# A change to a kernel

A Trainium2 kernel in raw Bass. Each change is traced through the code before it is run; then its result is given, and at the end why.

## The inputs

From the reference program:

~~~python
kernel_name = 'mk_sandwich_d1_jaxref_r4_72d827'
_drawn_inputs = setup_inputs
def setup_inputs(seed: int=0):
    np.random.seed(seed)
    _w = jnp.asarray
    def _L0_attn_setup():
        import jax, jax.numpy as jnp
        import numpy as np
        D_MODEL = 256
        NUM_HEADS = 16
        D_H = D_MODEL // NUM_HEADS
        BATCH, SEQ = (4, 512)
        key = jax.random.key(seed)
        kx, kq, kk, kv, ko = jax.random.split(key, 5)
        sigma = (2.0 / (D_MODEL + D_MODEL)) ** 0.5
        def trunc(k):
            return jax.random.truncated_normal(k, -3.0, 3.0, (D_MODEL, D_MODEL), dtype=jnp.float32) * sigma
        return {'x': jax.random.normal(kx, (BATCH, SEQ, D_MODEL), dtype=jnp.float32), 'Wq': trunc(kq), 'Wk': trunc(kk), 'Wv': trunc(kv), 'Wo': trunc(ko)}
    _L0_attn_in = _L0_attn_setup()
    def _L0_ffn_setup():
        import jax, jax.numpy as jnp
        import numpy as np
        ALPHA = 1.702
        LIMIT = 7.0
        TOP_K = 2
        key = jax.random.key(seed)
        ks = jax.random.split(key, 4)
        B, S, H, E, I = (2, 256, 256, 8, 512)
        return {'hidden_states': jax.random.normal(ks[0], (B, S, H), jnp.float32), 'router_weight': jax.random.normal(ks[1], (E, H), jnp.float32), 'router_bias': jnp.zeros((E,), jnp.float32), 'gate_up_proj': jax.random.normal(ks[2], (E, H, 2 * I), jnp.float32) * 0.02, 'gate_up_bias': jnp.zeros((E, 2 * I), jnp.float32), 'down_proj': jax.random.normal(ks[3], (E, I, H), jnp.float32) * 0.02, 'down_bias': jnp.zeros((E, H), jnp.float32)}
    _L0_ffn_in = _L0_ffn_setup()
    _d = {'L0_attn_x': _L0_attn_in['x'], 'L0_attn_Wq': _L0_attn_in['Wq'], 'L0_attn_Wk': _L0_attn_in['Wk'], 'L0_attn_Wv': _L0_attn_in['Wv'], 'L0_attn_Wo': _L0_attn_in['Wo'], 'L0_ffn_router_weight': _L0_ffn_in['router_weight'], 'L0_ffn_router_bias': _L0_ffn_in['router_bias'], 'L0_ffn_gate_up_proj': _L0_ffn_in['gate_up_proj'], 'L0_ffn_gate_up_bias': _L0_ffn_in['gate_up_bias'], 'L0_ffn_down_proj': _L0_ffn_in['down_proj'], 'L0_ffn_down_bias': _L0_ffn_in['down_bias']}
    _x0 = _d['L0_attn_x']
    _d['L0_attn_x'] = jax.random.normal(jax.random.fold_in(jax.random.key(seed), 1), (8, 1024, 256), dtype=_x0.dtype)
    del _x0
    return _d
def setup_inputs(seed=0):
    import zlib
    import numpy as np
    out = dict(_drawn_inputs(seed))
    spreads = {'L0_ffn_router_bias': (0.0, 0.486),
     'L0_ffn_gate_up_bias': (0.0, 0.1),
     'L0_ffn_down_bias': (0.0, 0.1)}
    factors = {}
    for name, (base, spread) in spreads.items():
        noise = np.random.default_rng([zlib.crc32(name.encode()), seed]).standard_normal(out[name].shape)
        drawn = base * np.exp(spread * noise) if base else spread * noise
        out[name] = jnp.asarray(drawn.astype(out[name].dtype))
    for name, factor in factors.items():
        out[name] = (out[name] * factor).astype(out[name].dtype)
    return out
~~~

## The kernel

This version passes the check below. Parts that the changes do not touch are left out, as marked.

~~~python
from contextlib import ExitStack
import concourse.bass as bass
from concourse import mybir
ALU = mybir.AluOpType
ACT = mybir.ActivationFunctionType
AX = mybir.AxisListType
F32 = mybir.dt.float32
BF16 = mybir.dt.bfloat16
I32 = mybir.dt.int32
U32 = mybir.dt.uint32
P = 128
QUAD = 32
B, S, D = 8, 1024, 256
T = B * S
H, DH = 16, 16
KT = D // P
# ... lines 17 to 20 left out
E, I = 8, 512
TOPK = 2
# ... lines 23 to 29 left out
ROW = D + 5
REGION = T + P
TILES = T * TOPK // P + E
DUMMY = E * REGION
SPARE = 12
# ... lines 35 to 48 left out
class Marks:
# ... lines 50 to 54 left out
    def wait(self, engine):
        engine.wait_ge(self.sem, self.start + self.n)
def due(starts, offset, slot):
    return [n for n, start in enumerate(starts) if start + offset == slot]
def attention_layer(nc, x, wq_t, wk_t, wv_t, wo_t, router_t, router_bias, qk_parts, v_aug, o_t, rden, x1, xs, acc, consts, ident_b, after,
                    kept, expert_weights, w_dn_in, biases_in):
    HEADS, QUADS = B * H, B * H // 4
    SETS, AHEAD = 3, 6
    MAXC = [(i, k0, min(HALF, (i + 1) * P - k0)) for i in range(SB) for k0 in range(0, (i + 1) * P, HALF)]
    EXPC = [(j, q0 := max(j * P, bank * HALF), (bank + 1) * HALF - q0)
            for bank in range(2) for j in range(SB) if j * P < (bank + 1) * HALF]
    NM, NE = len(MAXC), len(EXPC)
# ... lines 67 to 70 left out
    DIAGONAL = [c for c, (j, q0, w) in enumerate(EXPC) if q0 == j * P]
    ND = len(DIAGONAL)
    PAIRS, PER = T // 256, 4
    WIDE = 2 * P
    HEAD_SLOTS = NM // 4
    BEGIN = -AHEAD * HEAD_SLOTS
    EARLY = 4
# ... lines 78 to 97 stand in the diff
    with ExitStack() as ctx:
        def sb(name, shape, dt=F32):
            return ctx.enter_context(nc.sbuf_tensor(name, shape, dt))
        def sem(name):
            return ctx.enter_context(nc.semaphore(name))
        space, w_dn, b_dn, b_gu, gate_up_bias, down, down_bias = expert_weights
        w_qk = space[:, 0:1024].rearrange("p (k n) -> p k n", k=KT)
        w_v = space[:, 1024:1536].rearrange("p (k n) -> p k n", k=KT)
        ax = space[:, 1536:2560].rearrange("p (u c d) -> p u c d", u=2, c=2)
        xn = space[:, 2560:3072].rearrange("p (c d) -> p c d", c=2)
        xn_t = space[:, 3072:4096].rearrange("p (u k t) -> p u k t", u=2, k=KT)
# ... lines 109 to 122 left out
        blank = sb("blank", [P, 1024])
# ... lines 124 to 129 left out
        w_o = sb("w_o", [P, KT, D])
        w_r = sb("w_r", [P, KT, E])
        bias_r = sb("bias_r", [P, E])
        o_in = sb("o_in", [P, 2, KT, WIDE])
        den = sb("den", [P, 2, H * WIDE // P])
        rd_in = sb("rd_in", [P, 2, KT, WIDE])
        cx = sb("c_x", [P, 2, 2, D])
        y = sb("c_y", [P, 2, 2, D])
        x1_sb = sb("x1_sb", [P, 2, 2, D])
        h = sb("c_h", [P, 2, 2 * PER, ROW])
        h_t = sb("h_t", [P, KT, WIDE])
# ... lines 141 to 146 left out
        logits = sb("logits", [P, 2, 2 * PER, E])
        top = sb("top", [P, 2, 2 * PER, E])
        top_at = sb("top_at", [P, 2, 2 * PER, E], U32)
        diff = sb("diff", [P, 2 * PER, E])
        ex = sb("ex", [P, 2 * PER, E])
        total = sb("total", [P, 2 * PER])
        rtotal = sb("rtotal", [P, 2 * PER])
        at_f = sb("at_f", [P, 2 * PER, TOPK])
        hot = sb("hot", [P, 2 * PER, TOPK, E])
        sels = {n: sb(f"sel{n}", [P, n + 1, E], BF16) for n in (4, 2 * PER)}
        pos = sb("pos", [P, 2 * PER, E])
        prod = sb("prod", [P, 2 * PER, TOPK, E])
        slot_f = sb("slot_f", [P, 2 * PER * TOPK])
        slot_i = sb("slot_i", [P, 2, 2 * PER * TOPK], I32)
        zero_at = sb("zero_at", [P, E], I32)
        count = sb("count", [P, E])
        above = sb("above", [P, E, T // P])
# ... lines 164 to 190 left out
        o_loads = [sem(f"o_loads{u}") for u in range(2)]
        den_in, rd_out, rd_loads, cx_in = ([sem(f"{n}{u}") for u in range(2)] for n in ("den_in", "rd_out", "rd_loads", "cx_in"))
        c_den, c_on, c_w, c_raw, c_st, c_agg, c_varred, c_negated, c_rooted, c_shifted = (sem("c_" + n) for n in (
            "den", "on", "w", "raw", "st", "agg", "var", "neg", "root", "shift"))
        c_yn, c_x1, c_hn, c_tps, c_ht, c_r, c_lg, c_top, c_ix = (sem("c_" + n) for n in (
            "yn", "x1", "hn", "tps", "ht", "r", "lg", "top", "ix"))
        g_ex_in, g_ex, g_at, g_hot, g_sel, g_k, g_pos, g_base, g_total, g_rtotal, g_row, g_prod, g_slot_f, g_slots = (sem("g_" + n) for n in (
            "ex_in", "ex", "at", "hot", "sel", "k", "pos", "base", "total", "rtotal", "row", "prod", "slot_f", "slots"))
        x1_out = [sem(f"x1_out{u}") for u in range(2)]
        scattered = [sem(f"scattered{u}") for u in range(2)]
        base_set, sel_set, zero_at_ready, zeros_out, chain = (sem("g_" + n) for n in ("base_set", "sel_set", "zero_at", "zeros", "chain"))
# ... lines 202 to 205 left out
        o_v = o_t.rearrange("(b t q) (s z d) (j c) -> b j t z q s d c", b=B, t=KT, s=4, z=2, c=WIDE)[:, :, :, 0]
        den_v = o_t.rearrange("(b q) (s r) (j c n) -> b j r q s c n", b=B, s=4, j=PER, n=H * WIDE // P)[:, :, DH]
        def w_view(bank):
            return bank.rearrange("p (c d) -> p c d", c=2)
        def ring_of(g):
            b, first = GROUPS[g][0] // PER, GROUPS[g][0] % PER * 2
# ... lines 212 to 217 stand in the diff
            def load_heads(quad):
                b, s, u, row = quad // 4, quad % 4, quad % SETS, 0
                for z, often in ((0, 3), (1, 2), (2, 1)):
                    for k in range(often):
                        rows = slice(row, row + DH)
# ... lines 223 to 226 left out
                        row += DH
# ... lines 228 to 231 left out
            for j, w in enumerate((wq_t, wk_t)):
# ... lines 233 to 238 left out
            sp.dma_start(acc[0:P], blank[:, 0:D]).then_inc(acc_zero, 16)
            sp.dma_start(xs[DUMMY:DUMMY + SPARE * P].rearrange("(c p) d -> p c d", p=P),
                         blank[:, 0:ROW].unsqueeze(1).broadcast_to([P, SPARE, ROW])).then_inc(acc_zero, 16)
            for g in SLOTS:
                quad, c = divmod(g, NE)
                for a in due(A_AT, 9, g):
                    u, b, j = a % 2, a // PER, a % PER
# ... lines 246 to 252 left out
                for a in pairs_due(-1, -9, g):
                    if a + 2 < PAIRS:
                        sp.wait_ge(a_xn, a + 1)
                        sp.dma_start(ax[:, a % 2], x_v[a + 2]).then_inc(ax_in[a % 2], 16)
                if g == BEGIN:
                    for u in range(2):
                        sp.wait_ge(qk_out[u], EARLY // 2 * Q_STORES * 16)
                        sp.wait_ge(v_out[u], EARLY // 2 * 16)
                    for early in range(SETS):
# ... lines 262 to 272 stand in the diff
                        sp.wait_ge(c_on, r - 1)
                    for t in range(KT):
                        sp.dma_start(rd_in[:, u, t], rden[r, t * 8:(t + 1) * 8].unsqueeze(1).broadcast_to([8, DH, WIDE])).then_inc(rd_loads[u], 16)
                    if r >= 2:
                        sp.wait_ge(c_x1, r - 1)
                    sp.dma_start(cx[:, u], x_v[r]).then_inc(cx_in[u], 16)
                if 0 < quad and quad + 2 < QUADS and c == 0:
                    for u in range(2):
                        sp.wait_ge(qk_out[u], ((quad + 2) // 4 + 1) * PER // 2 * Q_STORES * 16)
                    sp.wait_ge(e_done, quad * NE * 4)
                    load_heads(quad + 2)
                if 0 <= quad < QUADS and c == 6:
                    sp.wait_ge(o_copied, 2 * quad + 1)
                    sp.dma_start(o_t[quad, :, 0:HALF], ot[:, 0]).then_inc(o_out[0], 16)
                if 0 < quad <= QUADS and c == 2:
                    sp.wait_ge(o_copied, 2 * quad)
                    sp.dma_start(o_t[quad - 1, :, HALF:S], ot[:, 1]).then_inc(o_out[1], 16)
                    if quad + 2 < QUADS:
                        for u in range(2):
                            sp.wait_ge(v_out[u], ((quad + 2) // 4 + 1) * PER // 2 * 16)
                        load_values(quad + 2)
# ... lines 294 to 300 stand in the diff
                        sp.wait_ge(rd_out[u], r // 2 * 16)
                    sp.dma_start(den[:, u], den_v[b, j]).then_inc(den_in[u], 16)
                    if r >= 2:
                        sp.wait_ge(c_w, r - 1)
                    for t in range(KT):
                        sp.dma_start(o_in[:, u, t], o_v[b, j, t]).then_inc(o_loads[u], 16)
                for r in due(C_AT, 9, g):
                    sp.wait_ge(c_x1, r + 1)
                    sp.dma_start(x1_v[r], x1_sb[:, r % 2]).then_inc(x1_out[r % 2], 16)
                if g == NE * 27:
                    for u in range(2):
                        sp.wait_ge(qk_out[u], PAIRS // 2 * Q_STORES * 16)
                        sp.wait_ge(v_out[u], PAIRS // 2 * 16)
                    sp.wait_ge(a_v, PAIRS)
                    for e in range(E):
                        sp.dma_start(w_dn[:, e], down[e].rearrange("(k p) n -> p k n", p=P)).then_inc(w_dn_in, 16)
# ... lines 317 to 328 stand in the diff
            sp.wait_ge(acc_zero, 10 * 16)
            sp.wait_ge(zeros_out, E * 16)
        @block.gpsimd
        def _(pool):
            pool.memset(blank[:], 0.0).then_inc(blank_set, 1)
# ... lines 334 to 342 left out
            for g in SLOTS:
                if 0 <= g < NE * QUADS and g % NE in DIAGONAL:
                    quad, c = divmod(g, NE)
# ... lines 346 to 355 left out
                if part == 2 and 1 <= head <= HEADS:
                    n = head - 1
                    slot = n % (SETS * 4)
                    pool.wait_ge(rows_sb, n + 1)
                    pool.dma_start(qs[ROWS:ROWS_M, slot], mrow[:]).then_inc(rows_in, 16)
                for a in pairs_due(-4, -14, g):
# ... lines 362 to 365 left out
                    pool.tensor_tensor(a_var[:, u], a_mv[:, u, :, 1], consts["eps"][:, 0:2], ALU.add).then_inc(a_varred, 1)
                    pool.tensor_tensor(a_minus[:, u], a_mv[:, u, :, 0], consts["minus"][:, 0:2], ALU.mult).then_inc(a_negated, 1)
                    pool.wait_ge(a_varred, a + 1)
                    pool.tensor_tensor(a_rstd[:, u], a_var[:, u], consts["power"][:, 0:2], ALU.pow).then_inc(a_rooted, 1)
# ... lines 370 to 382 stand in the diff
                            pool.wait_ge(c_yn if k == 0 else c_hn, r - 1)
                        pool.tensor_tensor(c_var[:, k, u], c_mv[:, k, u, :, 1], consts["eps"][:, 0:2], ALU.add).then_inc(c_varred, 1)
                        pool.tensor_tensor(c_minus[:, k, u], c_mv[:, k, u, :, 0], consts["minus"][:, 0:2], ALU.mult).then_inc(c_negated, 1)
                        pool.wait_ge(c_varred, n + 1)
                        pool.tensor_tensor(c_rstd[:, k, u], c_var[:, k, u], consts["power"][:, 0:2], ALU.pow).then_inc(c_rooted, 1)
# ... lines 388 to 394 stand in the diff
                    if r >= 2:
                        pool.wait_ge(x1_out[u], r // 2 * 16)
                        pool.wait_ge(c_hn, r - 1)
                    pool.tensor_tensor(x1_sb[:, u], y[:, u], cx[:, u], ALU.add).then_inc(c_x1, 1)
# ... lines 399 to 402 left out
                for i in due(S_AT, 0, g):
                    n, k = SCATTERS[i]
# ... lines 405 to 407 left out
                    pool.indirect_dma_start(out=xs, out_offset=bass.IndirectOffsetOnAxis(slot_i[:, half, first * TOPK + k:first * TOPK + k + 1], 0),
                                            in_=h[:, half, first + k // TOPK], in_offset=None).then_inc(scattered[half], 16)
        @block.vector
        def _(dve):
# ... lines 412 to 414 left out
            for e in range(E):
                last = dve.memset(base[:, e:e + 1], float(e * REGION))
            last.then_inc(base_set, 1)
            def maximum(m):
# ... lines 419 to 423 left out
                if k0 + w == (i + 1) * P:
                    if m >= RJ:
                        dve.wait_ge(s_cmax, m - RJ + 1)
                    dve.tensor_tensor_reduce(summed[:, m % RJ, 0:w], ps_s[:, m % RS, 0:w], after[:, HALF - w:HALF], 1.0, LOWEST,
                                             ALU.add, ALU.max, dst).then_inc(s_cmax, 1)
# ... lines 429 to 446 left out
            def choose(n, q):
# ... lines 448 to 450 left out
                if q == 0:
                    dve.wait_ge(c_ix, GROUPS[n][-1] + 1)
# ... lines 453 to 456 left out
                    dve.tensor_copy(at_f[:, 0:tiles], top_at[:, half, rows, 0:TOPK]).then_inc(g_at, 1)
                elif q == 1:
# ... lines 459 to 461 left out
                    for k in range(TOPK):
# ... lines 463 to 465 left out
                elif q == 2:
                    dve.wait_ge(g_hot, n + 1)
                    dve.tensor_tensor(sels[tiles][:, 0:tiles], hot[:, 0:tiles, 0], hot[:, 0:tiles, 1], ALU.add).then_inc(g_sel, 1)
            def place(n, q):
                half, first, tiles = ring_of(n)
                rows = slice(first, first + tiles)
                mine = h[:, half, rows]
                b = GROUPS[n][0] // PER
                if q == 0:
                    dve.wait_ge(g_k, n + 1)
                    if n >= 1:
                        dve.wait_ge(g_prod, n)
                    dve.tensor_tensor(pos[:, 0:tiles], ps_w[:, 0:tiles * E].rearrange("p (c e) -> p c e", e=E),
                                      base.unsqueeze(1).broadcast_to([P, tiles, E]), ALU.add).then_inc(g_pos, 1)
                    dve.wait_ge(g_pos, n + 1)
                    dve.tensor_tensor(base, base, ps_w[:, tiles * E:(tiles + 1) * E], ALU.add).then_inc(g_base, 1)
                elif q == 1:
                    for k in range(TOPK):
                        last = dve.tensor_tensor(prod[:, 0:tiles, k], hot[:, 0:tiles, k], pos[:, 0:tiles], ALU.mult)
                    last.then_inc(g_prod, 1)
                    dve.wait_ge(g_ex, n + 1)
                    dve.reduce_sum(total[:, 0:tiles], ex[:, 0:tiles], AX.X).then_inc(g_total, 1)
                elif q == 2:
                    dve.wait_ge(g_prod, n + 1)
                    dve.reduce_sum(slot_f[:, 0:tiles * TOPK], prod[:, 0:tiles].rearrange("p c k e -> p (c k) e"), AX.X).then_inc(g_slot_f, 1)
                    dve.wait_ge(g_total, n + 1)
                    dve.reciprocal(rtotal[:, 0:tiles], total[:, 0:tiles]).then_inc(g_rtotal, 1)
                elif q == 3:
                    dve.tensor_copy(mine[:, :, D + 2:D + 4], at_f[:, 0:tiles])
                    dve.tensor_scalar(mine[:, :, D + 4], consts["place"][:, first:first + tiles], float(b * S), None, ALU.add)
                    dve.wait_ge(g_rtotal, n + 1)
                    dve.tensor_tensor(mine[:, :, D:D + 2], ex[:, 0:tiles, 0:TOPK],
                                      rtotal[:, 0:tiles].unsqueeze(2).broadcast_to([P, tiles, TOPK]), ALU.mult).then_inc(g_row, 1)
                    dve.wait_ge(g_slot_f, n + 1)
                    dve.tensor_copy(slot_i[:, half, first * TOPK:(first + tiles) * TOPK], slot_f[:, 0:tiles * TOPK]).then_inc(g_slots, 1)
            for g in SLOTS:
                for s in range(4):
                    m = (g - BEGIN) * 4 + s
                    if 0 <= m < HEADS * NM + NM and m % NM == ROWS_AT and m >= NM:
                        max_rows(m // NM - 1)
# ... lines 506 to 521 stand in the diff
                            if a >= 1:
                                dve.wait_ge(a_agg, a)
                            for t in range(2):
                                last = dve.bn_stats(a_stats[:, t], ax[:, a % 2, t])
                            last.then_inc(a_st, 1)
                        for r in due(C_AT, 3, g):
# ... lines 528 to 533 left out
                        for r in due(C_AT, 9, g):
                            dve.wait_ge(c_x1, r + 1)
                            if r >= 1:
                                dve.wait_ge(c_agg, MOMENTS.index((r - 1, 1)) + 1)
                            for t in range(2):
                                last = dve.bn_stats(c_stats[:, 1, t], x1_sb[:, r % 2, t])
                            last.then_inc(c_st, 1)
                        for r in due(C_AT, 17, g):
                            half, t = r // PER % 2, r % PER * 2
# ... lines 543 to 545 left out
                            last.then_inc(c_top, 1)
                        for r in due(C_AT, 18, g):
                            half, t = r // PER % 2, r % PER * 2
                            dve.wait_ge(c_top, r + 1)
                            for c in range(t, t + 2):
# ... lines 551 to 565 stand in the diff
                            remainder(a, 1)
                        for a in pairs_due(-5, -15, g):
                            u = a % 2
                            dve.wait_ge(a_st, a + 1)
                            if a >= 2:
                                dve.wait_ge(a_shifted, a - 1)
# ... lines 572 to 579 stand in the diff
                                    dve.wait_ge(c_shifted, MOMENTS.index((r - 2, k)) + 1)
                                for t in range(2):
                                    last = dve.bn_aggr(c_mv[:, k, u, t], c_stats[:, k, t])
                                last.then_inc(c_agg, 1)
                        for r in due(C_AT, 16, g):
                            half, t = r // PER % 2, r % PER * 2
                            dve.wait_ge(c_r, r + 1)
                            dve.tensor_tensor(logits[:, half, t:t + 2], ps_w[:, 0:2 * E].rearrange("p (c e) -> p c e", e=E),
                                              bias_r[:].unsqueeze(1).broadcast_to([P, 2, E]), ALU.add).then_inc(c_lg, 1)
            dve.wait_ge(g_base, len(GROUPS))
            dve.tensor_copy(zero_at[:], base).then_inc(zero_at_ready, 1)
# ... lines 591 to 593 left out
            mark.on(dve.tensor_tensor(above[:], count[:].unsqueeze(2).broadcast_to([P, E, T // P]),
                                      consts["tile_at"][:, 0:T // P].unsqueeze(1).broadcast_to([P, E, T // P]), ALU.is_gt))
# ... lines 596 to 598 left out
            mark.on(dve.tensor_tensor(upto[:], n_tiles[:].unsqueeze(1).broadcast_to([P, E, E]),
                                      consts["not_after"].rearrange("p (e f) -> p e f", f=E), ALU.mult))
            mark.on(dve.tensor_scalar(step[:], n_tiles[:], -float(P), float(REGION), ALU.mult, ALU.add))
# ... lines 602 to 604 left out
            dve.wait_ge(pv_done, QUADS * NE)
# ... lines 606 to 608 left out
            mark.on(dve.tensor_tensor(moved, past, step[:].unsqueeze(1).broadcast_to([P, ENTRIES, E]), ALU.mult))
# ... lines 610 to 613 left out
            mark.on(dve.tensor_tensor(table[:, 0], entry[:, 0], consts["tile_at"], ALU.add))
# ... lines 615 to 617 left out
        def _(act):
            act.preload_act_table(ACT.Exp)
            act.wait_ge(v_ones, 1)
            def exponential(g, s):
                quad, c = divmod(g, NE)
# ... lines 623 to 633 left out
            def head_out(quad, k):
                act.wait_ge(pv_done, quad * NE + (FIRST if k == 0 else NE))
# ... lines 636 to 649 left out
            for g in SLOTS:
                quad, c = divmod(g, NE)
                for s in range(4):
                    if 0 <= g + 1 < NE * QUADS:
# ... lines 654 to 657 left out
                    if s == 1:
                        if 0 <= quad < QUADS and c == FIRST + 1:
                            head_out(quad, 0)
                        if 0 < quad <= QUADS and c == 1:
                            head_out(quad - 1, 1)
                    if s == 2:
                        for a in due(A_AT, 0, g):
# ... lines 665 to 668 left out
                            act.activation(xn_t[:, a % 2], bank.rearrange("p (k t) -> p k t", k=KT), ACT.Copy).then_inc(a_xt, 1)
# ... lines 670 to 696 left out
                        for r in due(C_AT, 1, g):
                            bank = ps_w[:] if r < LATE else ps_s[:, r % 2]
                            act.wait_ge(c_w, r + 1)
                            if r >= 2:
                                act.wait_ge(c_x1, r - 1)
                            act.activation(y[:, r % 2], w_view(bank), ACT.Copy).then_inc(c_raw, 1)
                        for r in due(C_AT, 6, g):
# ... lines 704 to 708 left out
                            last.then_inc(c_yn, 1)
                        for r in due(C_AT, 11, g):
                            u, b = r % 2, r // PER
                            act.wait_ge(c_shifted, MOMENTS.index((r, 1)) + 1)
                            if r % PER == 0 and b >= 2:
                                act.wait_ge(scattered[b % 2], scatters_before(b) * 16)
                            for t in range(2):
                                last = act.activation(h[:, b % 2, r % PER * 2 + t, 0:D], x1_sb[:, u, t], ACT.Identity,
                                                      bias=c_shift[:, 1, u, t:t + 1], scale=c_rstd[:, 1, u, t:t + 1])
                            last.then_inc(c_hn, 1)
                        for r in due(C_AT, 14, g):
                            bank = ps_w[:] if r < LATE else ps_e[:, r % 2]
                            act.wait_ge(c_tps, r + 1)
                            if r >= 1:
                                act.wait_ge(c_r, r)
                            act.activation(h_t[:], bank.rearrange("p (k t) -> p k t", k=KT), ACT.Copy).then_inc(c_ht, 1)
                        for n in groups_due(20, 20, g):
                            tiles = len(GROUPS[n]) * 2
                            act.wait_ge(g_ex_in, n + 1)
# ... lines 728 to 733 stand in the diff
            def bank_free():
                if used:
                    pe.wait_ge(*used[-1])
            def max_scores(m):
                head, c = divmod(m, NM)
                i, k0, w = MAXC[c]
                slot = head % (SETS * 4)
# ... lines 741 to 746 left out
                pe.matmul(ps_s[:, m % RS, 0:w], qs[0:ROWS, slot, i * P:(i + 1) * P], ks[0:ROWS, slot, k0:k0 + w],
# ... lines 748 to 752 left out
            def exp_scores(g, s):
                quad, c = divmod(g, NE)
                slot = quad % SETS * 4 + s
# ... lines 756 to 761 left out
                pe.matmul(ps_e[:, n % RE, 0:w], ks[0:ROWS_M, slot, j * P:(j + 1) * P], qs[0:ROWS_M, slot, q0:q0 + w],
                          start=True, stop=True).then_inc(e_scores, 1)
            def weigh(g):
                quad, c = divmod(g, NE)
# ... lines 766 to 776 left out
                for s in range(4):
                    last = pe.matmul(ps_o[s * QUAD:(s + 1) * QUAD, at:at + w], vs[:, u, j, s], pw[:, (g * 4 + s) % RP, 0:w],
                                     start=(j == 0), stop=(c + 1 in (FIRST, NE)))
                last.then_inc(pv_done, 1)
            def turn_over(a):
# ... lines 782 to 786 left out
                for k in range(KT):
# ... lines 788 to 790 left out
            def q_or_k(a, m, steps):
# ... lines 792 to 803 left out
                for step in steps:
                    w, k = divmod(step, KT)
                    last = pe.matmul(bank[:, w * WIDE:(w + 1) * WIDE], w_qk[:, k, (2 * m + w) * P:(2 * m + w + 1) * P], xn_t[:, u, k],
                                     start=(k == 0), stop=(k == KT - 1))
                if steps[-1] == 3:
                    last.then_inc(a_qk, 1)
            def values(a, t):
# ... lines 811 to 817 left out
                for k in range(KT):
                    last = pe.matmul(bank[:, t * D:(t + 1) * D], xn_t[:, a % 2, k, t * P:(t + 1) * P], w_v[:, k],
                                     start=(k == 0), stop=(k == KT - 1))
                if t == 1:
                    last.then_inc(a_v, 1)
            def project(r, t):
                u = r % 2
                if t == 1:
                    bank = ps_w if r < LATE else ps_s[:, u]
                elif r < LATE:
# ... lines 828 to 830 left out
                else:
                    bank = ps_s[:, u]
                    if r == LATE:
                        pe.wait_ge(s_cmax, HEADS * NM)
                    elif r >= LATE + 2:
# ... lines 836 to 838 left out
                if t == 0:
                    pe.wait_ge(c_on, r + 1)
                for k in range(KT):
                    last = pe.matmul(bank[:, t * D:(t + 1) * D], o_in[:, u, k, t * P:(t + 1) * P], w_o[:, k],
                                     start=(k == 0), stop=(k == KT - 1))
                if t == 1:
                    last.then_inc(c_w, 1)
            def turn_rows(r):
                if r < LATE:
# ... lines 848 to 850 left out
                else:
                    bank = ps_e[:, r % 2]
                    if r == LATE:
                        pe.wait_ge(e_done, NE * QUADS * 4)
                    elif r >= LATE + 2:
                        pe.wait_ge(c_ht, r - 1)
                pe.wait_ge(c_hn, r + 1)
                b, t0 = r // PER, r % PER * 2
                for k in range(KT):
# ... lines 860 to 863 left out
            def route(r, t):
# ... lines 865 to 868 left out
                for k in range(KT):
                    last = pe.matmul(ps_w[:, t * E:(t + 1) * E], h_t[:, k, t * P:(t + 1) * P], w_r[:, k],
                                     start=(k == 0), stop=(k == KT - 1))
                if t == 1:
                    last.then_inc(c_r, 1)
            def rank(n):
                tiles = len(GROUPS[n]) * 2
                sel = sels[tiles]
                bank_free()
                used.append((g_base, n + 1))
                pe.wait_ge(g_sel, n + 1)
                pe.matmul(ps_w[:, 0:(tiles + 1) * E], consts["before_b"], sel[:, 0:tiles + 1].rearrange("p c e -> p (c e)"), start=True, stop=False)
                for f in range(tiles):
                    last = pe.matmul(ps_w[:, (f + 1) * E:(tiles + 1) * E].rearrange("p (c e) -> p c e", e=E), consts["ones_b"],
                                     sel[:, f:f + 1].broadcast_to([P, tiles - f, E]), start=False, stop=(f == tiles - 1))
                last.then_inc(g_k, 1)
            for g in SLOTS:
# ... lines 886 to 890 left out
                for s in range(4):
                    m = (g - BEGIN) * 4 + s
                    if 0 <= m < HEADS * NM:
                        max_scores(m)
                    if NM <= m < HEADS * NM + NM and m % NM == ROWS_AT:
                        max_rows(m // NM - 1)
# ... lines 897 to 903 stand in the diff
                    if s == 1:
                        for a in due(A_AT, 0, g):
                            turn_over(a)
                        for a in due(A_AT, 1, g):
# ... lines 908 to 916 left out
                        for r in due(C_AT, 0, g):
                            project(r, 0)
                        for r in due(C_AT, 1, g):
                            project(r, 1)
                        for r in due(C_AT, 14, g):
# ... lines 922 to 927 stand in the diff
                        for r in due(C_AT, 15, g):
                            route(r, 0)
                if 0 < g <= NE * QUADS:
                    weigh(g - 1)
def expert_stage(nc, xs, acc, gate_up, w_dn, biases, loaded, consts, table, expert_f, load_x1):
    b_gu, b_dn = biases
    weights_in, biases_in = loaded
    with ExitStack() as ctx:
# ... lines 936 to 939 left out
        xin = sb("d_xin", [P, 2, ROW])
        w_gu = sb("w_gu", [P, 2, KT, 2 * I])
        is_it = sb("is_it", [P, 2, TOPK])
        part_of = sb("part_of", [P, 2, TOPK])
        weight = sb("weight", [P, TILES + 3])
        place = sb("place", [P, TILES + 3], I32)
        place_now = sb("place_now", [P, 2], I32)
        pad = sb("d_pad", [P, 1])
        x_t = sb("x_t", [P, 2, KT, P])
# ... lines 949 to 956 left out
        ps_x = ctx.enter_context(nc.psum_tensor("ps_x", [P, KT, P], F32))
# ... lines 958 to 968 left out
        def _(sp):
            def slots(j):
                return sp.value_load(table[0:1, 0, bass.ds(j, 1)], min_val=0, max_val=DUMMY + (SPARE - 1) * P)
            def load(j, u):
                sp.dma_start(xin[:, u], xs[bass.ds(slots(j), P), :]).then_inc(x_in[u], 16)
            def load_weights(n, u):
                e = sp.value_load(table[0:1, 1, bass.ds(n, 1)], min_val=0, max_val=E - 1)
                sp.dma_start(w_gu[:, u:u + 1], gate_up[bass.ds(e, 1)].rearrange("e (k p) n -> p e k n", p=P)).then_inc(w_in[u], 16)
# ... lines 977 to 992 left out
        def _(dve):
            def expert_of(n):
                return dve.value_load(table[0:1, 1, bass.ds(n, 1)], min_val=0, max_val=E - 1)
            def destine(n, i, u):
                dve.wait_ge(x_in[u], i * 16 + 16)
                dve.tensor_scalar(is_it[:, u], xin[:, u, D + 2:D + 4], expert_f[:, bass.ds(n, 1)], None, ALU.is_equal).then_inc(is_ready, 1)
                dve.wait_ge(is_ready, n + 1)
                dve.tensor_tensor(part_of[:, u], is_it[:, u], xin[:, u, D:D + 2], ALU.mult).then_inc(part_ready, 1)
                dve.tensor_tensor(place[:, bass.ds(n, 1)], xin[:, u, D + 4:D + 5], consts["row"], ALU.max).then_inc(taken, 1)
                dve.wait_ge(part_ready, n + 1)
                dve.reduce_sum(weight[:, bass.ds(n, 1)], part_of[:, u], AX.X).then_inc(taken, 1)
            def hidden(n, i, u):
                e = expert_of(n)
                dve.wait_ge(gu_ps, 2 * n + 1)
                for m in range(KI):
                    last = dve.tensor_scalar(gate[:, u, m], ps_g[:, u, 0, m], b_gu[:, bass.ds(e, 1), m], LIMIT, ALU.add, ALU.min)
# ... lines 1009 to 1011 left out
                for m in range(KI):
                    last = dve.tensor_scalar(up[:, m], ps_g[:, u, 1, m], b_gu[:, bass.ds(e, 1), KI + m], LIMIT + 1, ALU.add, ALU.min)
# ... lines 1014 to 1016 left out
                dve.scalar_tensor_tensor(mid[:], up[:], 1 - LIMIT, gate[:, u], ALU.max, ALU.mult).then_inc(mid_ready, 1)
                dve.wait_ge(mid_ready, n + 1)
                dve.wait_ge(sig_ready, n + 1)
                dve.tensor_tensor(act_h[:, u], mid[:], sig[:, u], ALU.mult).then_inc(act_ready, 1)
            def bias_rows(n, u):
# ... lines 1022 to 1024 left out
                dve.tensor_tensor(biased[:, u], ps_y[:, u, 0:D], b_dn[:, bass.ds(e, 1)], ALU.add).then_inc(y_biased, 1)
            dve.wait_ge(biases_in, 2 * 16)
            dve.tensor_scalar(b_gu[:, :, KI:2 * KI], b_gu[:, :, KI:2 * KI], 1.0, None, ALU.add).then_inc(one_more, 1)
# ... lines 1028 to 1036 left out
        def _(act):
# ... lines 1038 to 1048 left out
            for pairs in (range(0, T // P), range(T // P, TILES // 2)):
                with act.Fori(pairs.start, pairs.stop) as i:
                    if pairs.start == 0:
                        load_x1(act, i)
                    for u in range(2):
# ... lines 1054 to 1059 left out
                        act.activation(y[:, u], biased[:, u], ACT.Copy, scale=weight[:, bass.ds(n, 1)]).then_inc(y_ready, 1)
        @block.gpsimd
        def _(pool):
            def prepare(n, u):
                pool.wait_ge(y_ready, n + 3)
                pool.tensor_tensor(place_now[:, u:u + 1], place[:, bass.ds(n, 1)], consts["zero"].bitcast(I32), ALU.add).then_inc(place_ready, 1)
                pool.wait_ge(place_ready, n + 1)
                pool.wait_ge(carried, n + 1)
                pool.tensor_tensor(pad[:], consts["zero"], consts["zero"], ALU.add).then_inc(carried, 1)
            def add(u):
                pool.indirect_dma_start(out=acc, out_offset=bass.IndirectOffsetOnAxis(place_now[:, u:u + 1], 0),
                                        in_=y[:, u], in_offset=None, compute_op=ALU.add).then_inc(y_out, 16)
# ... lines 1072 to 1074 left out
            add(0)
# ... lines 1076 to 1078 left out
            add(1)
            with pool.Fori(1, TILES // 2) as i:
                for u in range(2):
# ... lines 1082 to 1085 left out
                    add(u)
            pool.wait_ge(y_out, TILES * 16)
        @block.tensor
        def _(pe):
            def expert_of(n):
                return pe.value_load(table[0:1, 1, bass.ds(n, 1)], min_val=0, max_val=E - 1)
            def gate_or_up(n, i, u, half, first=False):
# ... lines 1093 to 1096 left out
                for m in range(half * KI, half * KI + KI):
                    for k in range(KT):
                        last = pe.matmul(ps_g[:, u, half, m % KI], w_gu[:, u, k, m * P:(m + 1) * P], x_t[:, u, k],
                                         start=(k == 0), stop=(k == KT - 1))
                last.then_inc(gu_ps, 1)
            def turn_rows(u):
                for k in range(KT):
# ... lines 1104 to 1113 left out
            def turn(n, i, u, first=False):
# ... lines 1115 to 1121 left out
                for m in range(KI):
                    last = pe.matmul(ps_y[:, u, 0:D], act_h[:, u, m], w_dn[:, bass.ds(e, 1), m], start=(m == 0), stop=(m == KI - 1))
# ... lines 1124 to 1130 left out
def combine_stage(nc, acc, x1, x1_in, out):
    STEPS = 2 * B
    RA, RO = 6, 3
    with ExitStack() as ctx:
# ... lines 1135 to 1168 left out
        def _(pool):
            pool.wait_ge(x1_in, T // P * 16)
            for n in range(STEPS):
# ... lines 1172 to 1174 left out
                pool.tensor_tensor(res[:, n % RO], normed[:, n % 2], x1[:, n * NB:(n + 1) * NB], ALU.add).then_inc(added, 1)
# ... lines 1176 to 1182 left out
        def _(dve):
# ... lines 1184 to 1193 left out
            def normalise(n):
# ... lines 1195 to 1199 left out
                for c in range(NB):
                    last = dve.tensor_scalar(normed[:, n % 2, c], moe[:, n % RA, c], mv[:, n % 2, c, 0:1],
                                             rstd[:, n % 2, c:c + 1], ALU.subtract, ALU.mult)
# ... lines 1203 to 1208 left out
def ffn_attention_kernel(nc, x, wq_t, wk_t, wv_t, wo_t, router_t, router_bias, gate_up, gate_up_bias, down, down_bias,
# ... lines 1210 to 1212 left out
    qk_parts = scratch("qk_parts", [B, 2, 2, PARTS, P, S], BF16)
    v_aug = scratch("v_aug", [B, 4, P, SB, 4, 2 * DH])
    o_t = scratch("o_t", [B * H // 4, P, S])
    rden = scratch("rden", [T // 256, H, 256])
    x1 = scratch("x1", [T, D])
    xs = scratch("xs", [DUMMY + SPARE * P, ROW])
    acc = scratch("acc", [T + P, D])
    with ExitStack() as ctx:
# ... lines 1221 to 1238 left out
        for n, name in enumerate(("ident_b", "ones_b", "before_b")):
            consts[name] = c16[:, n * P:(n + 1) * P]
        attention_layer(nc, x, wq_t, wk_t, wv_t, wo_t, router_t, router_bias, qk_parts, v_aug, o_t, rden, x1, xs, acc, consts,
                        consts["ident_b"], c16[:, 3 * P:3 * P + HALF], (base[:], table, expert_f),
                        (space, w_dn, b_dn, b_gu, gate_up_bias, down, down_bias), weights_in, biases_in)
        x1_sb = sb("x1_all", [P, T // P, D])
        x1_v = x1.rearrange("(p n) d -> p n d", p=P)
        def load_x1(engine, n):
            engine.dma_start(x1_sb[:, bass.ds(n, 1)], x1_v[:, bass.ds(n, 1)]).then_inc(x1_in, 16)
        expert_stage(nc, xs, acc, gate_up, w_dn, (b_gu, b_dn), (weights_in, biases_in), consts, table, expert_f, load_x1)
        combine_stage(nc, acc, x1_sb, x1_in, out)
COLUMNS = (("ident", P), ("iota_e", E), ("row", 1), ("region", E), ("tile_at", ENTRIES), ("tile", ENTRIES),
           ("not_after", E * E), ("eps", NB), ("power", NB), ("minus", NB), ("place", SB), ("zero", 1))
def constants():
    import numpy as np
    index = np.arange(P)
    wide = {
        "ident": np.eye(P), "iota_e": np.arange(E), "row": index.reshape(P, 1), "region": np.arange(E) * REGION,
        "tile_at": np.arange(ENTRIES) * P, "tile": np.arange(ENTRIES),
        "not_after": (np.arange(E)[None, :] <= np.arange(E)[:, None]).reshape(-1),
        "place": index[:, None] + P * np.arange(SB)[None, :] + P, "zero": np.zeros(1),
# ... lines 1260 to 1264 left out
    after = index[None, :] > index[:, None]
# ... lines 1266 to 1292 left out
~~~

## The check

Each version is built for the chip and then run in the instruction-level simulator with its race detector on. The run must end, and the outputs must be finite and agree with the reference within bounds. A version can fail by a data race, a semaphore race, a deadlock, NaN or inf, wrong values, a read of memory that it has not written, or a refusal by the build. The simulator fills memory that was never written with NaN and refuses most reads of bytes that still belong to an earlier tile.

## Change 1, to the kernel above

~~~diff
--- before.py
+++ after.py
@@ -78,20 +78,26 @@
     A_AT = [BEGIN - 18 + 3 * a for a in range(EARLY)] + [BEGIN - 5, BEGIN + 2] + [NE * (a - 6) - 4 for a in range(6, PAIRS)]
     FIRST_EVEN = 6
     LATE = PAIRS - PER
-    C_AT = [NE * (r + 4) + 3 for r in range(LATE)] + [NE * QUADS + d for d in (4, 7, 12, 15)]
-    GROUPS = [range(PER * b, PER * b + PER) for b in range(B - 1)] + [range(LATE, LATE + 2), range(LATE + 2, PAIRS)]
+    C_AT = [NE * (r + 4) + 3 for r in range(LATE)] + [NE * QUADS + d for d in (3, 4, 21, 22)]
+    QUICK = LATE - PER
+    for r in range(QUICK, LATE):
+        C_AT[r] = C_AT[QUICK] + 6 * (r - QUICK)
+    GROUPS = [range(PER * b, PER * b + PER) for b in range(B - 2)] + [range(r, r + 2) for r in range(QUICK, PAIRS, 2)]
     G_AT = [C_AT[pairs[-1]] for pairs in GROUPS]
     SCATTERS = [(n, k) for n, pairs in enumerate(GROUPS) for k in range(len(pairs) * 2 * TOPK)]
-    STEADY = range(B - 1)
+    STEADY = range(B - 2)
     EVEN = [30 + d for turn in range(0, 4 * NE, NE) for d in (turn, turn + 6, turn + 7, turn + 9, turn + 10)]
-    S_AT = [G_AT[n] + (EVEN[k] if n in STEADY else 22 + k) for n, k in SCATTERS]
+    S_AT = [G_AT[n] + (30 + k if n == B - 3 else EVEN[k] if n in STEADY else 27 + k) for n, k in SCATTERS]
     SLOTS = range(A_AT[0] - 6, max(S_AT) + 2)
     MOMENTS = [(r, k) for slot, k, r in sorted((C_AT[r] + 3 + 6 * k, k, r) for r in range(PAIRS) for k in range(2))]
     def groups_due(steady, late, slot):
         return [n for n, start in enumerate(G_AT) if start + (steady if n in STEADY else late) == slot]
+    def rows_due(steady, quick, late, slot):
+        return [r for r, start in enumerate(C_AT) if start + (steady if r < QUICK else quick if r < LATE + 2 else late) == slot]
     def pairs_due(early, steady, slot):
         return [n for n, start in enumerate(A_AT) if start + (early if n < FIRST_EVEN else steady) == slot]
     LOADS = 12
+    NEVER = SLOTS.stop + NE * QUADS
     Q_STORES = 4
     base, table, expert_f = kept
     iota_e = consts["iota_e"]
@@ -212,6 +218,13 @@
             return b % 2, first, len(GROUPS[g]) * 2
         def scatters_before(b):
             return sum(2 * PER * TOPK for e in range(b % 2, b, 2))
+        def clear_ends(engine, experts):
+            engine.wait_ge(zero_at_ready, 1)
+            for u in range(2):
+                engine.wait_ge(scattered[u], (T // P) * TOPK // 2 * 16)
+            for e in experts:
+                row = engine.value_load(zero_at[0:1, e:e + 1], min_val=0, max_val=E * REGION - P)
+                engine.dma_start(xs[bass.ds(row, P), :], blank[:, 0:ROW]).then_inc(zeros_out, 16)
         block = ctx.enter_context(nc.Block())
         @block.sync
         def _(sp):
@@ -262,11 +275,11 @@
                         load_heads(early)
                     for early in range(SETS):
                         load_values(early)
-                for r in due(C_AT, -6, g):
+                for r in rows_due(-6, -6, -15, g):
                     u, b, j = r % 2, r // PER, r % PER
                     sp.wait_ge(c_den, r + 1)
                     sp.dma_start(rden[r].rearrange("h (c t) -> (h c) t", c=P // H), den[:, u]).then_inc(rd_out[u], 16)
-                for r in due(C_AT, -5, g):
+                for r in rows_due(-5, -4, -12, g):
                     u = r % 2
                     sp.wait_ge(rd_out[u], (r // 2 + 1) * 16)
                     if r >= 2:
@@ -294,7 +307,7 @@
                 if 2 <= quad < 10 and c == 10:
                     sp.dma_start(acc_v[:, (quad - 2) * 2:(quad - 1) * 2],
                                  blank[:, 0:1024].unsqueeze(1).broadcast_to([P, 2, 1024])).then_inc(acc_zero, 16)
-                for r in due(C_AT, -8, g):
+                for r in rows_due(-8, -8, -17, g):
                     u, b, j = r % 2, r // PER, r % PER
                     sp.wait_ge(o_out[j // 2], (4 * b + 4) * 16)
                     if r >= 2:
@@ -317,12 +330,7 @@
                     sp.dma_start(b_gu.rearrange("p e m -> p (e m)"), gate_up_bias).then_inc(biases_in, 16)
                     sp.dma_start(b_dn.rearrange("p e d -> p (e d)"),
                                  down_bias.rearrange("(a e) d -> a (e d)", a=1).broadcast_to([P, E * D])).then_inc(biases_in, 16)
-            sp.wait_ge(zero_at_ready, 1)
-            for u in range(2):
-                sp.wait_ge(scattered[u], (T // P) * TOPK // 2 * 16)
-            for e in range(E):
-                row = sp.value_load(zero_at[0:1, e:e + 1], min_val=0, max_val=E * REGION - P)
-                sp.dma_start(xs[bass.ds(row, P), :], blank[:, 0:ROW]).then_inc(zeros_out, 16)
+            clear_ends(sp, range(0, E // 2))
             for u in range(2):
                 sp.wait_ge(x1_out[u], PAIRS // 2 * 16)
                 sp.wait_ge(o_out[u], QUADS * 16)
@@ -370,13 +378,13 @@
                     pool.wait_ge(a_negated, a + 1)
                     pool.wait_ge(a_rooted, a + 1)
                     pool.tensor_tensor(a_shift[:, u], a_minus[:, u], a_rstd[:, u], ALU.mult).then_inc(a_shifted, 1)
-                for r in due(C_AT, -3, g):
+                for r in due(C_AT[0:QUICK], -3, g):
                     u = r % 2
                     pool.wait_ge(o_loads[u], (r // 2 + 1) * KT * 16)
                     pool.wait_ge(rd_loads[u], (r // 2 + 1) * KT * 16)
                     pool.tensor_tensor(o_in[:, u], o_in[:, u], rd_in[:, u], ALU.mult).then_inc(c_on, 1)
-                for k, offset in enumerate((5, 10)):
-                    for r in due(C_AT, offset, g):
+                for k, offsets in enumerate(((5, 4, 4), (10, 10, 10))):
+                    for r in rows_due(*offsets, g):
                         u, n = r % 2, MOMENTS.index((r, k))
                         pool.wait_ge(c_agg, n + 1)
                         if r >= 2:
@@ -388,7 +396,7 @@
                         pool.wait_ge(c_negated, n + 1)
                         pool.wait_ge(c_rooted, n + 1)
                         pool.tensor_tensor(c_shift[:, k, u], c_minus[:, k, u], c_rstd[:, k, u], ALU.mult).then_inc(c_shifted, 1)
-                for r in due(C_AT, 7, g):
+                for r in due(C_AT[0:QUICK], 7, g):
                     u = r % 2
                     pool.wait_ge(c_yn, r + 1)
                     pool.wait_ge(cx_in[u], (r // 2 + 1) * 16)
@@ -506,16 +514,30 @@
                     if 0 <= m < HEADS * NM:
                         maximum(m)
                     if s == 0:
-                        for r in due(C_AT, -6, g):
+                        for r in rows_due(-6, -6, -15, g):
                             u = r % 2
                             dve.wait_ge(den_in[u], (r // 2 + 1) * 16)
                             dve.reciprocal(den[:, u], den[:, u]).then_inc(c_den, 1)
+                        for r in rows_due(NEVER, -2, -4, g):
+                            u = r % 2
+                            dve.wait_ge(o_loads[u], (r // 2 + 1) * KT * 16)
+                            dve.wait_ge(rd_loads[u], (r // 2 + 1) * KT * 16)
+                            dve.wait_ge(c_on, r)
+                            dve.tensor_tensor(o_in[:, u], o_in[:, u], rd_in[:, u], ALU.mult).then_inc(c_on, 1)
+                        for r in rows_due(NEVER, 7, 7, g):
+                            u = r % 2
+                            dve.wait_ge(c_yn, r + 1)
+                            dve.wait_ge(cx_in[u], (r // 2 + 1) * 16)
+                            dve.wait_ge(x1_out[u], r // 2 * 16)
+                            dve.wait_ge(c_hn, r - 1)
+                            dve.wait_ge(c_x1, r)
+                            dve.tensor_tensor(x1_sb[:, u], y[:, u], cx[:, u], ALU.add).then_inc(c_x1, 1)
                         for n in groups_due(19, 19, g):
                             choose(n, 0)
                     if s == 1:
-                        for n in groups_due(22, 19, g):
+                        for n in groups_due(22, 20, g):
                             choose(n, 1)
-                        for n in groups_due(27, 21, g):
+                        for n in groups_due(27, NEVER, g):
                             place(n, 0)
                         for a in pairs_due(-6, -16, g):
                             dve.wait_ge(ax_in[a % 2], (a // 2 + 1) * 16)
@@ -551,15 +573,17 @@
                                 last = dve.max_index(top_at[:, half, c], top[:, half, c], logits[:, half, c])
                             last.then_inc(c_ix, 1)
                     if s == 2:
-                        for n in groups_due(25, 19, g):
+                        for n in groups_due(25, 21, g):
                             choose(n, 2)
-                        for n in groups_due(27, 21, g):
+                        for n in groups_due(27, 24, g):
                             place(n, 1)
-                        for n in groups_due(28, 21, g):
+                        for n in groups_due(28, 25, g):
                             place(n, 2)
-                        for n in groups_due(29, 21, g):
+                        for n in groups_due(29, 26, g):
                             place(n, 3)
                     if s == 3:
+                        for n in groups_due(NEVER, 23, g):
+                            place(n, 0)
                         for a in due(A_AT, 2, g):
                             remainder(a, 0)
                         for a in due(A_AT, 4, g):
@@ -572,8 +596,8 @@
                             for t in range(2):
                                 last = dve.bn_aggr(a_mv[:, u, t], a_stats[:, t])
                             last.then_inc(a_agg, 1)
-                        for k, offset in enumerate((4, 9)):
-                            for r in due(C_AT, offset, g):
+                        for k, offsets in enumerate(((4, 3, 3), (9, 9, 9))):
+                            for r in rows_due(*offsets, g):
                                 u, n = r % 2, MOMENTS.index((r, k))
                                 dve.wait_ge(c_st, n + 1)
                                 if r >= 2:
@@ -728,6 +752,7 @@
                             if n >= 1:
                                 act.wait_ge(g_row, n)
                             act.activation(ex[:, 0:tiles], diff[:, 0:tiles], ACT.Exp).then_inc(g_ex, 1)
+            clear_ends(act, range(E // 2, E))
         @block.tensor
         def _(pe):
             used = []
@@ -897,7 +922,7 @@
                     if 0 <= g + 1 < NE * QUADS:
                         exp_scores(g + 1, s)
                     if s == 0:
-                        for n in groups_due(27, 20, g):
+                        for n in groups_due(27, NEVER, g):
                             rank(n)
                         for a in due(A_AT, 4, g):
                             q_or_k(a, 1, (1,))
@@ -922,6 +947,8 @@
                             turn_rows(r)
                         for r in due(C_AT, 16, g):
                             route(r, 1)
+                        for n in groups_due(NEVER, 23, g):
+                            rank(n)
                     if s == 2:
                         for a in due(A_AT, 3, g):
                             q_or_k(a, 1, (0,))
~~~

### Trace

1. The hunks in order.
 - Timetable: moves `C_AT` for rows 24 to 31, splits batch 6 into two groups, and changes `S_AT`, `STEADY`, `rows_due` and `NEVER`.
 - `clear_ends`: touches `zero_at`, `blank`, `xs`, `scattered` and `zeros_out`; split over two queues.
 - SP: moves `rd_out`, `rd_in`/`cx`, `den`/`o_in` transfers.
 - SP tail: half the clears.
 - Pool: multiply and x1 add only for r < 24; earlier moments.
 - DVE: new `o_in` multiply and `x1_sb` add; moves `choose`, `place` and `bn_aggr`.
 - ACT tail: the other clears.
 - PE: late `rank` moves to +23, s=1.

2. Numbers. PAIRS=32, QUADS=32, LATE=28, QUICK=24. `EXPC` has 4+8 entries, so NE=12; NM=12, HEAD_SLOTS=3, BEGIN=-18. `C_AT[23]`=327; rows 24..27 are 339, 345, 351, 357; rows 28..31 are 387, 388, 405, 406. Groups 0..5 have four rows, 6..9 have two. `G_AT[5..9]` = 327, 345, 357, 388, 406. Scatters: group 5 at 357..372, 6 at 372..379, 7 at 384..391, 8 at 415..422, 9 at 433..440. `SLOTS.stop` is 442, and `NEVER` plus any positive start lies beyond it.

3. Does SP wait for an `o_t` store that it issues later? `sp.wait_ge(o_out[j // 2], (4 * b + 4) * 16)`. Row 24 loads at 331 and needs half 0 of quad 27, stored at 12·27+6=330. Row 26 loads at 343 and needs half 1, stored at 338. Row 28 at 370 would precede the store of quad 31 (378), but `r < LATE + 2` gives rows 28 and 29 offset -8: 379 and 380, after 378. Rows 30 and 31 load at 388 and 389, after 386. No cycle.

4. The other SP waits. Row 30 at 388 waits `c_w` ≥ 29, from `project(28, 1)` at 388; its `c_on` 29 comes from DVE at 385, whose inputs SP issued at 379 and 383. At 393 SP waits `c_x1` ≥ 29, from DVE at 394. That add needs `c_yn` 29 (ACT 393), `cx_in[0]` issued at 383, and `x1_out[0]` ≥ 14·16, last from row 26's store at 360. None lies behind SP's stalled point. Row 31 at 394 repeats it with DVE 395. Row 26 at 347 needs `c_x1` 25 from DVE 346.

5. Do shared load semaphores admit a later transfer? Row 24 waits `o_loads[0]` and `rd_loads[0]` ≥ 13·2·16. Row 26's `o_in` load waits `c_w` ≥ 25 and its `rd_in` load waits `c_on` ≥ 25, both after that use. `den` reuse is held by `rd_out`, `cx` by `c_x1`. Each total is reached only by the intended loads.

6. Two engines now increment `c_on` and `c_x1`. DVE's first new instructions wait `c_on` ≥ 24 and `c_x1` ≥ 24, so all Pool increments precede; later ones wait for r. Pool's last are at 324 and 334. The x1 add also waits `c_yn`, `cx_in`, the store of r-2 through `x1_out`, and `c_hn` ≥ r-1, so every outside reader of the old `x1_sb` slot is finished; its statistics read was on DVE itself and fed `c_hn`. Both operands are SBUF, full partitions, legal on DVE.

7. Is the moment order still that of `MOMENTS`? (25,0) and (24,1) both have key 348; k breaks the tie, so (25,0) is first. DVE statistics run offset 3 before 9 at 348, s=1. `bn_aggr` at s=3 runs k=0 offset 3, then k=1 offset 9, both 348. Pool at 349 runs k=0 offset 4, then k=1 offset 10. All agree; 354 and 360 repeat the pattern. Late rows give 390, 391, 396, 397, then 408, 409, 414, 415. The `c_stats` reuse by (29,1) at 397 follows `bn_aggr` of (28,1) at 396, s=3.

8. `ps_w` in the quick rows. PE order: project(24) 339-340, turn(23) 341, route(23) 342-343, project(25) 345-346, project(26) 351-352, turn(24) 353, rank(5) 354 s=0, route(24) 354 s=2 to 355 s=1, project(27) 357-358, turn(25) 359, route(25) 360-361, turn(26) 365, route(26) 366-367, rank(6) 368, turn(27) 371, route(27) 372-373, rank(7) 380. No use cuts into another row's two-part use. The last attention pair starts at 296, clear of these. The bodies that call `bank_free` in `project`, `turn_rows` and `route` are left out, but are unchanged; `rank` shows `used.append((g_base, n + 1))`.

9. Consecutive late rows are new: at 388 `project(29, 0)` comes before `project(28, 1)`. With r ≥ LATE, `bank = ps_s[:, u]`, so the two are in different buffers, and `c_w` still rises for 28 before 29. Single `h_t`: ACT copies row 29 at 402 after `c_r` ≥ 29, which route(28,1) gives at PE 403 s=1. PE reaches that through turn_rows(29) and route(28,0), needing `c_ht` 29 from 401. Then route(29,0) follows at 403 s=2, after DVE's logits for 28 at 403 s=3, which need only `c_r` 29. This crossing of slots closes without a cycle. Rows 30 and 31 repeat it.

10. Routing groups. Group 6: `max_index` of row 25 at 363, choose 364, 365, 366, rank 368 s=1, place(0) 368 s=3, then 369, 370, 371, scatter from 372. Exp at 365 precedes `g_ex` use at 369. `g_sel` at 366 precedes rank. Group 7 chooses from 376, after place(6,3) at 371; group 9 from 425, after place(8,3) at 414. So single `hot`, `ex`, `prod`, `at_f` are not overtaken. `sels` has the 4-tile entry; its rewrite by DVE follows the `g_k` wait of the preceding place.

11. Ring reuse. Row 24's `h` write at 350 waits `scattered[0]` ≥ 48·16, groups 0, 2, 4; group 4's last scatter is 279+66=345. Row 28 at 398 waits for 1, 3, 5, last at 372. `slot_i` and the extra `h` columns follow through `c_hn` to `c_ix` to `choose`. Groups 6 and 7 take tiles 0..3 and 4..7 of half 0.

12. The clears. Each engine waits `zero_at_ready` and 64·16 on both `scattered`; each half has four batches of 16 scatters, 64. The regions per expert are disjoint. `blank` was memset by Pool; SP's hidden blank wait is not printed, but `blank_set` exists, and ACT's work depends on Pool and SP work issued later. The Trainium skill's DMA page allows plain copies from ACT's hardware queue. `zeros_out` gets 4·16 from each queue, and SP's retained `zeros_out, E * 16` needs all of them, so mixed arrival cannot satisfy it early. The value load on ACT has the form used on SP.

13. No fault stands. The riskiest new access is DVE's `x1_sb` add, closed by `x1_out`, `c_hn`, `c_yn` and `dve.wait_ge(c_x1, r)`. The late-row PE interleaving closes by `ps_s[:, u]` and the `c_r`/`c_ht` order. Remaining doubt is in unprinted wait lines. The forecast is a pass.

Verdict before the run: it passes the check (chance of passing: 84 in 100).

### Result

The version passed the check. It also gave the right result on a Trainium2 chip.

## Why change 1 passed

A near version deadlocked:

~~~text
DeadlockException: Deadlock detected!
simulate(): machine quiescent with 24 timeline(s) still parked — deadlock:
  Core 0: PE waits for DVE, DVE waits for PE.
  The program has branches, so an instruction said to be still to come may never run.
  Core 0: PE is stuck at I-15803 (
~~~

From that version to this one:

~~~diff
--- before.py
+++ after.py
@@ -98,5 +98,5 @@
         return [n for n, start in enumerate(A_AT) if start + (early if n < FIRST_EVEN else steady) == slot]
     LOADS = 12
-    NEVER = -SLOTS.stop
+    NEVER = SLOTS.stop + NE * QUADS
     Q_STORES = 4
     base, table, expert_f = kept
~~~

The easiest place to break is the sentinel `NEVER`, which must move an offset outside every slot for the groups or rows that do not use it. The largest scatter slot is 406+27+7=440, so `SLOTS.stop` is 442. `SLOTS` starts at `A_AT[0] - 6` = -42, so some negative slots are real.

In the near version `NEVER = -SLOTS.stop` is -442. Group 9 starts at 406, and 406-442=-36 lies inside `SLOTS`. At that slot `groups_due(27, NEVER, g)` calls `rank(9)` on PE, which stops at `pe.wait_ge(g_sel, n + 1)`, that is 10. It also calls `place(9, 0)` on DVE, which stops at `dve.wait_ge(g_k, n + 1)`, also 10. Each increment lies behind the other engine's wait: "PE waits for DVE, DVE waits for PE". The message does not name these semaphores, so the pair is likely, but the one differing line leads to it.

The passing `NEVER = SLOTS.stop + NE * QUADS` is 442+384=826. Every start in `C_AT` and `G_AT` is at least 51, so each sum is past the last slot. The rule comes from the code: the calls are chosen by `start + offset == slot`, and each engine runs its queue in order.

The trace in hindsight. Step 2 decided it, with "`SLOTS.stop` is 442, and `NEVER` plus any positive start lies beyond it". It did not name the negative slots that make a negative sentinel dangerous, and step 13 ranked the `x1_sb` add higher. One detail of step 1 is false: row 24 keeps its old start of 339, so `C_AT` moves only for rows 25 to 31; nothing later in the trace rests on it. Steps 8 and 12 rested in part on left-out lines: the `bank_free` calls in `project`, `turn_rows` and `route`, and the wait for `blank_set` before `blank` is used. The simulator pass settles these for this version in the simulator. The separate chip result shows right values there, which does not prove that every order is guarded.

To carry over. When a slot schedule gains an offset meant never to fire, add it to the smallest and largest start and check that both sums fall on the same side of the whole slot range, negative prologue slots included.
